# A change to a kernel

A Trainium2 kernel in raw Bass. Each change is traced through the code before it is run; then its result is given, and at the end why.

## The inputs

From the reference program:

~~~python
kernel_name = 'mk_early_fusion_d1_tok_img512_r4_6033d2'
~~~

The reference program's inputs, by name, type and shape:

~~~text
x: float32 [64, 3, 224, 224]
txt: float32 [64, 128, 128]
L0_tok_W: float32 [128, 2352]
L0_tok_b: float32 [128]
L0_tok_class_token: float32 [1, 128]
L0_tok_pos_embed: float32 [65, 128]
L0_attn_W_qkv: float32 [128, 256]
L0_attn_gn_qkv_scale: float32 [256]
L0_attn_gn_qkv_bias: float32 [256]
L0_attn_rel_emb: float32 [32, 511]
L0_attn_gn_out_scale: float32 [128]
L0_attn_gn_out_bias: float32 [128]
L0_ffn_Wg: float32 [128, 8]
L0_ffn_W1: float32 [8, 128, 512]
L0_ffn_b1: float32 [8, 512]
L0_ffn_W2: float32 [8, 512, 128]
L0_ffn_b2: float32 [8, 128]
~~~

## The kernel

This version passes the check below. Parts that the changes do not touch are left out, as marked.

~~~python
from contextlib import ExitStack
import concourse.bass as bass
from concourse import mybir
F32 = mybir.dt.float32
F32R = mybir.dt.float32r
BF16 = mybir.dt.bfloat16
ACT = mybir.ActivationFunctionType
ALU = mybir.AluOpType
AX = mybir.AxisListType.X
P = 128
B, C_IN, IMG = 64, 3, 224
NP_, PATCH = 8, 28
NPATCH = NP_ * NP_
ROWS = C_IN * PATCH
TXT = 128
L = 1 + NPATCH + TXT
PAIRS = B // 2
T2 = 2 * L
H, HD, DK = 8, 16, 8
BH = 2 * H
OCT = 25
LP = 8 * OCT
RW = 2 * L - 1
GRP = 4
NG = (OCT + GRP - 1) // GRP
JC = [(0, 128), (128, L - 128)]
E, FF = 8, 512
NF = E * FF // P
RING = 8
LAG = 4
SUM_LAG = 2
GT = [(0, 97), (97, 97), (194, 96), (290, 96)]
GW = 97
GO = [0, GW, 2 * GW, 3 * GW]
LN_EPS, GN_EPS = 1e-5, 1e-4
NB0 = 2
XT = 4
NT0 = B // NB0
QS0 = PATCH // 4
NTOK = NB0 * NPATCH
X_ALL = 16 * C_IN * NB0
EMBED_FIRST = 9
TOK0 = 6
CO = {}
_at = 0
for _n, _w in (("ident", P), ("ones", P), ("cen", P), ("g8", P), ("g4", P), ("head", 2 * P), ("mask_h", H), ("mask_r", 8), ("mask_q", 8), ("place", HD + HD + HD)):
    CO[_n] = (_at, _w)
    _at += _w
NCONST = _at
EARLY = "st1 txt nb1 xt1 proj gmean gvar gaff nqk swap nv".split()
FIRST = ["cls", "clsv"] + EARLY
OUTPUT = "w2t ot otr ocopy".split()
SCHEDULE = (
    "qs0 ~grow ~w2t vt ~w2t am0 log0 am1 ~w2t qs1 log1 ~w2t qs2 am2 log2 qs3 log3 ~ot am3 log4 log5 ~hres ~bcast log6 log7 qs4 ~xin hkeep log8 log9 log10 ~otr log11 log12 txt tr0 ~a st1 tr1 ~a rel0 ~a tr2 rel1 nb1 tr3 inv rel2 tr4 rel3 tr5 rel4 ~ocopy tr6 xt1 rel5 ~a c rel6 proj pv0 rec0 gmean c pv1 rec1 gvar place0 place1 C gaff c omean c c C C nqk ovar C c C C oaff onorm C oh2 c swap mean2 C var2 nv top C c gate C C c c c c c c c gate2 c c"
).split()
STEPS = [s for s in SCHEDULE if s in ("~a", "~A")] + [s for s in SCHEDULE if s in ("c", "C")]
AHEAD = sum(s in ("~a", "~A") for s in STEPS)
BY_DVE = [f for f, s in enumerate(STEPS) if s in ("~A", "C")]
BY_POOL = [f for f, s in enumerate(STEPS) if s in ("~a", "c")]
assert len(STEPS) == NF and SCHEDULE.count("~w2t") == LAG and AHEAD <= LAG
assert all(f < NF - SUM_LAG for f in BY_DVE)
FILLS = (OCT + 1) // 2
QS = (0, 5, 10, 15, 20, OCT)
AM = (0, 7, 13, 19, OCT)
LOGS = 4
def piece_of(cuts, i):
    o = min(2 * i + 1, OCT - 1)
    return sum(o >= c for c in cuts[1:])
def is_first(t):
    return isinstance(t, int) and t == 0
def resident(nc, ctx):
    sb = lambda n, s: ctx.enter_context(nc.sbuf_tensor(n, s, F32))
    return dict(
        con=sb("con", [P, NCONST]),
        wq_z=sb("wq_z", [P, H * DK]),
        wk_z=sb("wk_z", [P, H * DK]),
        wv_s=sb("wv_s", [P, P]),
        vec=sb("vec", [P, 16]),
        pos_t=sb("pos_t", [P, P]),
        b_bc=sb("b_bc", [P, P]),
        wg_s=sb("wg_s", [P, E]),
        b1_s=sb("b1_s", [P, NF]),
        b2_s=sb("b2_s", [P, E]),
        rv=sb("rv", [P, (LP + P) * HD]),
        w2_s=sb("w2_s", [P, NF, P]),
        rw=sb("rw", [P, RW]),
        rv_in=ctx.enter_context(nc.semaphore("rv_in")),
        w2_in=ctx.enter_context(nc.semaphore("w2_in")),
        const_in=ctx.enter_context(nc.semaphore("const_in")))
N_CONST = 16 * (15 + 8)
def fused_block(nc, arr, tok_scratch, u_scratch, g_scratch, out, R):
    with ExitStack() as ctx:
        sb = lambda n, s, d=F32: ctx.enter_context(nc.sbuf_tensor(n, s, d))
        sem = lambda n: ctx.enter_context(nc.semaphore(n))
        txt, w1 = arr["txt"], arr["w1"]
        con, wq_z, wk_z, wv_s, vec, pos_t, b_bc, wg_s, b1_s, b2_s, rv, w2_s, rw = (
            R[n] for n in "con wq_z wk_z wv_s vec pos_t b_bc wg_s b1_s b2_s rv w2_s rw".split())
        K = {n: con[:, a:a + w] for n, (a, w) in CO.items()}
        ident, ones, g8, g4 = K["ident"], K["ones"], K["g8"], K["g4"]
        b2x2 = sb("b2x2", [P, 1])
        half = sb("half", [P, 4])
# ... lines 102 to 110 left out
        t2 = sb("t2", [P, 2 * LP])
        e2 = sb("e2", [P, 2 * LP])
        q_f, q_mix = (sb(n, [P, 7 * 32]) for n in ("q_f", "q_mix"))
        k_f, k_sw = (sb(n, [P, LP]) for n in ("k_f", "k_sw"))
        st, st_o = sb("st", [P, 4, 6]), sb("st_o", [P, 2, 6])
        mv, mv_o = sb("mv", [P, 4, 2]), sb("mv_o", [P, 2, 2])
        gst, gst_o = (sb(n, [P, 7, 4]) for n in ("gst", "gst_o"))
        a_rep = sb("a_rep", [P, BH, LP])
        mx = sb("mx", [P, 32])
        sm = sb("sm", [P, 2, 32])
        inv = sb("inv", [P, OCT, 8])
# ... lines 122 to 132 left out
        ratio = sb("ratio", [P, T2])
        hres = sb("hres", [P, T2])
        o_s = sb("o_s", [P, 4, P])
        arena = sb("arena", [P, 2 * RING * T2 + 3 * OCT * P + OCT * P // 2 + OCT * L])
        used = 0
        def part(n):
            nonlocal used
            used += n
            return arena[:, used - n:used]
        ring = part(2 * RING * T2)
        gelu1, gelu2 = (ring[:, i * RING * T2:(i + 1) * RING * T2].rearrange("p (f l) -> p f l", l=T2) for i in range(2))
        w1_st = [ring[:, i * 4 * FF:(i + 1) * 4 * FF] for i in range(2)]
        q_bd = part(OCT * P // 2).rearrange("p (o b r) -> p o b r", b=H, r=8)
        a_bd, *pr = (part(OCT * P).rearrange("p (o b r) -> p o b r", b=BH, r=8) for _ in range(3))
        lp = part(OCT * L).rearrange("p (o l) -> p o l", l=L)
        wm = lp[:, :, 0:P].rearrange("p o (b r) -> p o b r", r=8)
        wt = arena[:, 0:PATCH * P].rearrange("p (s c) -> p s c", c=P)
# ... lines 150 to 152 left out
        bank = [ctx.enter_context(nc.psum_tensor(f"bank{i}", [P, 512], F32)) for i in range(8)]
        zb, yb, lg, pv, misc = bank[0:2], bank[2], bank[3:5], bank[5:7], bank[7]
        lt = bank[3:7]
        LN = {"2": (pv[0], t1, t2, rs2)}
        names = """w1_in w1_hi_ready w1_split setup_dve setup_pool setup_act tok_in txt_t h_ready kbn kmv_done kve krstd knb xk_ready xk_t x1 cls_c cls_cc cls_sq cls_v cls_ve cls_rstd qk_ready v_ready
            bn mv_ready gmean gspread gvar gve grstd affine_part affine norm exchanged q_spread a_spread a_masked u_out log_ready max_done log_done
            vt v_copied tr_ready tr0_copied tr1_copied wm_done pv_done pv_ready inv_part inv_ready rec_done o_part obn omv omean ospread ovar ove orstd oaff_part oaffine
            onorm h2_ready logits top_done dl_ready e_ready e1_ready gap_ready p1_part p1_ready gates_t gate_rows g_out p1_bc e_bc rstd_t rstd_rows r_out
            xp_done ffn_in xh_done gtmp otmp rel_ready z_ready z2_done g_done hres_done h_kept pool_sum dve_sum w2_done ot_ready o_t os_ready out_done""".split()
        S = {n: sem(n) for n in names}
# ... lines 163 to 171 left out
        GS, GB, OS, OB, CL = vec[:, 0:4], vec[:, 4:8], vec[:, 8:9], vec[:, 9:10], vec[:, 11:12]
        V2 = lambda t: t[:, 0:T2]
        block = ctx.enter_context(nc.Block())
        def steps(slot, s0, s1):
            return xt[slot].rearrange("p (n s) -> p s n", s=PATCH)[:, s0:s1, :]
        def first_pair(i, attend):
            if EMBED_FIRST <= i < EMBED_FIRST + len(FIRST):
                attend(FIRST[i - EMBED_FIRST], 0)
        def embed_done(eng):
            eng.wait_ge(S["x_used"], 4 * NT0)
# ... lines 182 to 206 left out
        def turns(eng, attend, mlp, end, setup=lambda: None):
            embed_done(eng)
            turn(attend, mlp, end, None, None, 0, 1, setup)
            turn(attend, mlp, end, None, 0, 1, 2)
            with eng.Fori(0, PAIRS - 3) as k:
                turn(attend, mlp, end, k, k + 1, k + 2, k + 3)
            turn(attend, mlp, end, PAIRS - 3, PAIRS - 2, PAIRS - 1, None)
            turn(attend, mlp, end, PAIRS - 2, PAIRS - 1, None, None)
            turn(attend, mlp, end, PAIRS - 1, None, None, None)
        def sum_wait(eng, f, n):
            if f < 0 and is_first(n):
                return
            who, name = (BY_DVE, "dve_sum") if f % NF in BY_DVE else (BY_POOL, "pool_sum")
            eng.wait_ge(S[name], n * len(who) + who.index(f % NF) + 1 - (len(who) if f < 0 else 0))
        def ring_wait(eng, sem_, f, n):
            eng.wait_ge(sem_, n * NF + f + 1)
        @block.sync
        def _(sp):
            def tokens(t, spread_free=lambda: None):
                sp.dma_start(hk[:, 0, :], tok_scratch[bass.ds(t * P, P), :]).then_inc(S["tok_in"], 16)
                spread_free()
                sp.dma_start(hk[:, 1:3, :], txt[bass.ds(t * 2, 2), :, :].rearrange("b t c -> t b c")).then_inc(S["tok_in"], 16)
            def repeat(dst, row, done):
                sp.dma_start(dst, row[0:T2].unsqueeze(0).broadcast_to([P, T2])).then_inc(done, 16)
            def repeat_gates(t):
                sp.wait_ge(S["gate_rows"], t + 1)
                sp.dma_start(g_scratch[0:2, :].rearrange("g (k p) -> (g k) p", k=4), gate_row[:, :]).then_inc(S["g_out"], 16)
                if not is_first(t):
                    sp.wait_ge(S["ffn_in"], t * 2)
                sp.wait_ge(S["g_out"], t * 16 + 16)
                repeat(g_bc[:, 1, :], g_scratch[1, :], S["p1_bc"])
                repeat(g_bc[:, 0, :], g_scratch[0, :], S["e_bc"])
            def spread(t):
                sp.wait_ge(S["norm"], t * 4 + 2)
                for src, x in enumerate((k_f, q_f)):
                    sp.dma_start(u_scratch[src, :, :, :].rearrange("d b i -> b d i"), x[:, 0:LP]).then_inc(S["u_out"], 16)
                sp.wait_ge(S["u_out"], t * 32 + 32)
                sp.dma_start(a_rep[:, :, :], u_scratch[:, :, :, :].rearrange("s d b i -> (s d) (b i)").unsqueeze(1)
                             .broadcast_to([2 * DK, 8, BH * LP])).then_inc(S["a_spread"], 16)
            def store(n):
                sp.wait_ge(S["os_ready"], n * 2 + 4)
                for k, (a, w) in enumerate(GT):
                    sp.dma_start(out[bass.ds(n * T2 + a, w), :], o_s[0:w, k, :]).then_inc(S["out_done"], 16)
            def load(i):
                for b in range(NB0):
                    for c in range(C_IN):
                        src = arr["x"][i * NB0 + b, c, :, :].rearrange("(y r) w -> r y w", r=PATCH)
                        dst = xt[i % XT][c * PATCH:(c + 1) * PATCH, b * NP_ * IMG:(b + 1) * NP_ * IMG]
                        sp.dma_start(dst.rearrange("r (y w) -> r y w", w=IMG), src).then_inc(x_in[i % XT], 16)
# ... lines 256 to 302 left out
        def _(pe):
            mm = nc.tensor.matmul
            def w2_step(f, n):
                if f == 0:
                    pe.wait_ge(S["os_ready"], n * 2 + 2)
                    pe.wait_ge(S["w2_in"], 16)
                sum_wait(pe, f, n)
                mm(yb[:, 0:T2], w2_s[:, f, :], gelu1[:, f % RING, :], start=(f == 0), stop=(f == NF - 1)).then_inc(S["w2_done"], 1)
# ... lines 311 to 324 left out
            def end(s, n, f):
                if s == "w2t":
                    w2_step(f, n)
                elif s == "otr":
                    pe.wait_ge(S["ot_ready"], n + 1)
                    for k, (a, w) in enumerate(GT):
                        i = nc.tensor.transpose(yb[0:w, k * P:(k + 1) * P], osum[:, a:a + w], ident)
                    i.then_inc(S["o_t"], 1)
            def mean_of(t):
                pe.wait_ge(S["h2_ready"], t * 2 + 2)
                mm(LN["2"][0][:, 0:T2], K["cen"], h2[:, :], start=True, stop=True).then_inc(S["mean2"], 1)
            def var_of(t):
                ps, _, sq, _ = LN["2"]
                pe.wait_ge(S["square2"], t + 1)
                for i, a in enumerate(GO):
                    m = mm(ps[0:GW, i:i + 1], sq[:, a:a + GW], ones[:, 0:1], start=True, stop=True)
                m.then_inc(S["var2"], 1)
                for i, a in enumerate(GO):
                    m = mm(pv[1][0:GW, 8 * i:8 * i + 8], t1[:, a:a + GW], wg_s[:, :], start=True, stop=True)
                m.then_inc(S["logits"], 1)
            def turn_rows(x, done):
                for k in range(3):
                    i = nc.tensor.transpose(misc[:, k * P:(k + 1) * P], x[:, k, :], ident)
                i.then_inc(done, 1)
            def transpose_v(t):
                pe.wait_ge(S["norm"], t * 4 + 4)
                for b in range(2):
                    for c, (j0, jn) in enumerate(JC):
                        i = nc.tensor.transpose(misc[0:jn, (2 * b + c) * P:(2 * b + c + 1) * P],
                                                e2[:, b * L + j0:b * L + j0 + jn], ident)
                i.then_inc(S["vt"], 1)
            def attend(s, t):
# ... lines 357 to 390 left out
                elif s[:3] == "log":
                    n = int(s[3:])
                    both = range(n, min(n + 2, FILLS)) if n % 2 == 0 else ()
                    for i in both:
                        if i == 0 or piece_of(QS, i) > piece_of(QS, i - 1):
                            pe.wait_ge(S["q_spread"], t * (len(QS) - 1) + piece_of(QS, i) + 1)
                        if i == 0 or piece_of(AM, i) > piece_of(AM, i - 1):
                            pe.wait_ge(S["a_masked"], t * (len(AM) - 1) + piece_of(AM, i) + 1)
                        if i >= LOGS:
                            pe.wait_ge(S["log_done"], t * FILLS + i - LOGS + 1)
                        for k in range(2 if 2 * i + 1 < OCT else 1):
                            o = 2 * i + k
                            mm(lt[(i + 2) % LOGS][:, k * 256:k * 256 + L], a_bd[:, o, :, :], rw[:, 192 - 8 * o:192 - 8 * o + L], start=(k == 0), stop=False, skip_group_check=True)
                    for k in range(2):
                        for i in both:
                            for half in range(2):
                                rows = slice(64 * half, 64 * half + 64)
                                to = 64 * (half ^ (i % 2))
                                if 2 * i + k < OCT:
                                    m = mm(lt[(i + 2) % LOGS][to:to + 64, k * 256:k * 256 + L], q_bd[rows, 2 * i + k, :, :], (k_sw if i % 2 else k_f)[rows, 0:L],
                                           start=False, stop=True, skip_group_check=True, tile_position=(64 * half, to))
                                    if half == 1 and (k == 1 or 2 * i + 1 == OCT):
                                        m.then_inc(S["log_ready"], 1)
                elif s[:2] == "tr":
                    g = int(s[2])
                    octs = range(g * GRP, min(OCT, (g + 1) * GRP))
                    for c, (j0, jn) in enumerate(JC):
                        if g == 0:
                            pe.wait_ge(S["log_done"], t * FILLS + FILLS - 2 + c)
                        else:
                            pe.wait_ge(S[f"tr{c}_copied"], t * NG + g)
# ... lines 422 to 425 left out
                elif s in ("pv0", "pv1"):
# ... lines 427 to 432 left out
                    for e in range(2):
                        for c, (j0, jn) in enumerate(JC):
                            for j in range(H // 2):
                                hh = 2 * j + e
                                m = mm(pv[b][32 * j:32 * j + 32, 0:LP], v_pad[b][0:jn, c, hh, :],
                                       pr[c][0:jn, :, H * b + hh, :], start=False,
                                       stop=False, skip_group_check=True, tile_position=(0, 32 * j))
                    m.then_inc(S["pv_done"], 1)
                elif s[:3] == "rel":
# ... lines 442 to 451 left out
                    for o in octs:
                        for c, (j0, jn) in enumerate(JC):
                            w = (8 * o + (0 if c else P)) * HD
                            for half in range(2):
                                m = mm(pv[g % 2][64 * half:64 * half + 64, (o - octs[0]) * 64:(o - octs[0]) * 64 + 64],
                                       rv[0:jn, w + 64 * half:w + 64 * half + 64], pr[c][0:jn, o, :, 4 * half:4 * half + 4],
                                       start=(c == 0), stop=(c == 1), skip_group_check=True, tile_position=(0, 64 * half))
                    m.then_inc(S["rel_ready"], 1)
                elif s in ("place0", "place1"):
# ... lines 461 to 480 left out
            def embed(i):
                if i >= 2:
                    pe.wait_ge(S["tok_copied"], i - 1)
                for s in range(PATCH):
                    if s % QS0 == 0:
                        who, piece = divmod(s // QS0, 2)
                        pe.wait_ge(S[("act_packed", "dve_packed")[who]], 2 * i + piece + 1)
                    m = mm(zb[i % 2][:, 0:P], xs[:, s, :], wt[:, s, :], start=(s == 0), stop=(s == PATCH - 1))
                    if s % QS0 == QS0 - 1:
                        m.then_inc(S["x_used"], 1)
            def ready():
                pe.wait_ge(S["w1_split"], 2)
                pe.wait_ge(S["tok_copied"], NT0)
# ... lines 494 to 502 left out
        def _(dve):
            v = nc.vector
            def carry_wait(k):
                v.memset(wait_slot[:, k:k + 1], 0.0)
            def mlp(f, n):
                dve.wait_ge(S["z_ready"], n * NF + f + 1)
                sum_wait(dve, f - RING, n)
                v.tensor_tensor(gelu2[:, f % RING, :], zb[f % 2][:, 0:T2], ratio[:, :], ALU.mult).then_inc(S["z2_done"], 1)
                if f - SUM_LAG in BY_DVE:
                    k = (f - SUM_LAG) % RING
                    dve.wait_ge(S["g_done"], n * (2 * NF) + 2 * (f - SUM_LAG) + 2)
                    v.tensor_tensor(gelu1[:, k, :], gelu1[:, k, :], gelu2[:, k, :], ALU.add).then_inc(S["dve_sum"], 1)
            def end(s, n, _f):
                if s == "ot":
                    dve.wait_ge(S["w2_done"], n * NF + NF + RING)
                    dve.wait_ge(S["hres_done"], n + 1)
                    v.tensor_tensor(osum[:, :], yb[:, 0:T2], hres[:, :], ALU.add).then_inc(S["ot_ready"], 1)
                elif s == "ocopy":
                    dve.wait_ge(S["o_t"], n + 1)
                    dve.wait_ge(S["out_done"], n * 64 + 64)
                    v.tensor_copy(o_s[0:GW, 0:2, :], yb[0:GW, 0:2 * P].rearrange("p (k c) -> p k c", k=2)).then_inc(S["os_ready"], 1)
                    v.tensor_copy(o_s[0:96, 2:4, :], yb[0:96, 2 * P:4 * P].rearrange("p (k c) -> p k c", k=2)).then_inc(S["os_ready"], 1)
            def center(t):
                ps, delta, sq, rs = LN["2"]
                dve.wait_ge(S["mean2"], t + 1)
                v.tensor_copy(V2(delta), ps[:, 0:T2]).then_inc(S["delta2"], 1)
                dve.wait_ge(S["delta2"], t + 1)
                v.tensor_tensor(sq[:, 0:4 * GW], delta[:, 0:4 * GW], delta[:, 0:4 * GW], ALU.mult).then_inc(S["square2"], 1)
            def from_rows(dst, done):
                v.tensor_copy(dst[:, :, 1:1 + NPATCH], misc[:, 0:P].rearrange("p (b l) -> p b l", b=2)).then_inc(done, 1)
                v.tensor_copy(dst[:, :, 1 + NPATCH:], misc[:, P:3 * P].rearrange("p (b l) -> p b l", b=2)).then_inc(done, 1)
            def group_spread(m, stats, gs, psum, ready, tmp, done, t):
                gm, dm, d2, spread = (gs[:, i, 0:m] for i in range(4))
                dve.wait_ge(ready, t + 1)
                v.tensor_copy(gm, psum)
                v.tensor_tensor(dm, stats[:, 0:m, 0], psum, ALU.subtract).then_inc(tmp, 1)
                dve.wait_ge(tmp, t * 2 + 1)
                v.tensor_tensor(d2, dm, dm, ALU.mult).then_inc(tmp, 1)
                dve.wait_ge(tmp, t * 2 + 2)
                v.tensor_tensor(spread, d2, stats[:, 0:m, 1], ALU.add).then_inc(done, 1)
            def group_affine(m, gs, rstd, part, done, scale, bias, t):
                gm, _, d2, _, rs, sc, bi = (gs[:, i, 0:m] for i in range(7))
                dve.wait_ge(rstd, t + 1)
                v.tensor_tensor(sc, scale, rs, ALU.mult).then_inc(part, 1)
                dve.wait_ge(part, t * 2 + 1)
                v.tensor_tensor(d2, gm, sc, ALU.mult).then_inc(part, 1)
                dve.wait_ge(part, t * 2 + 2)
                v.tensor_tensor(bi, bias, d2, ALU.subtract).then_inc(done, 1)
            def inverse_out(b, t):
                dve.wait_ge(S["pv_done"], t * 2 + b + 1)
                v.tensor_copy(t2[:, b * LP:b * LP + L], pv[b][:, 256:256 + L]).then_inc(S["rec_done"], 1)
            def attend(s, t):
# ... lines 555 to 609 left out
                elif s == "gvar":
                    dve.wait_ge(S["gvar"], t + 1)
                    v.tensor_scalar(gst[:, 4, :], lg[1][:, 0:4], GN_EPS, None, ALU.add).then_inc(S["gve"], 1)
                elif s == "gaff":
                    group_affine(4, gst, S["grstd"], S["affine_part"], S["affine"], GS, GB, t)
                elif s[:2] == "am":
                    o0, o1 = AM[int(s[2]):int(s[2]) + 2]
                    if s == "am0":
                        dve.wait_ge(S["a_spread"], t * 16 + 16)
                    v.tensor_tensor(a_bd[:, o0:o1, :, :],
                                    a_rep[:, :, 8 * o0:8 * o1].rearrange("p b (o r) -> p o b r", r=8),
                                    K["mask_q"].unsqueeze(1).unsqueeze(1).broadcast_to([P, o1 - o0, BH, 8]),
                                    ALU.mult).then_inc(S["a_masked"], 1)
                elif s[:3] == "log":
                    i = int(s[3:])
                    w = 2 if 2 * i + 1 < OCT else 1
                    src = lt[(i + 2) % LOGS][:, :].rearrange("p (k x) -> p k x", k=2)[:, 0:w, 0:L]
                    dve.wait_ge(S["log_ready"], t * FILLS + i + 1)
                    v.tensor_reduce(mx[:, 2 * i:2 * i + w], src, AX, ALU.max, negate=True).then_inc(S["max_done"], 1)
                elif s[:2] == "tr":
                    g = int(s[2])
                    w = min(OCT, (g + 1) * GRP) - g * GRP
                    dve.wait_ge(S["tr_ready"], t * 2 * NG + 2 * g + 1)
                    v.tensor_copy(pr[0][:, g * GRP:g * GRP + w, :, :].rearrange("p o b r -> p (o b r)"),
                                  lg[0][:, 0:w * P]).then_inc(S["tr0_copied"], 1)
                elif s == "inv":
                    dve.wait_ge(S["log_done"], t * FILLS + FILLS)
                    v.reciprocal(sm[:, 1, 0:OCT], sm[:, 0, 0:OCT]).then_inc(S["inv_part"], 1)
                    dve.wait_ge(S["inv_part"], t + 1)
                    v.tensor_tensor(inv[:, :, :], sm[:, 1, 0:OCT].unsqueeze(2).broadcast_to([P, OCT, 8]),
# ... lines 640 to 709 left out
            def pack(i):
                for piece in range(2):
                    if i:
                        dve.wait_ge(S["x_used"], 4 * (i - 1) + piece + 3)
                    dve.wait_ge(x_in[i % XT], (i // XT + 1) * X_ALL)
                    s = (2 + piece) * QS0
                    v.tensor_copy(xs[0:ROWS, s:s + QS0, :], steps(i % XT, s, s + QS0)).then_inc(S["dve_packed"], 1)
            def finish_tokens(i):
                o = tok_s[:, i % 2, :]
                dve.wait_ge(S["x_used"], 4 * i + 4)
                if i >= 2:
                    dve.wait_ge(tok_out[i % 2], 16 * (i // 2))
                v.tensor_tensor(o, zb[i % 2][:, 0:P], b_bc[:, :], ALU.add).then_inc(S["tok_added"], 1)
                dve.wait_ge(S["tok_added"], i + 1)
                v.tensor_tensor(o, o, pos_t[:, :], ALU.mult).then_inc(S["tok_copied"], 1)
# ... lines 725 to 743 left out
            def split_w1():
                for piece in range(2):
                    dve.wait_ge(S["w1_hi_ready"], piece + 1)
                    a = slice(2048 * piece, 2048 * piece + 2048)
                    v.tensor_tensor(w1_lo[:, a], w1_st[piece], w1_hi[:, a].bitcast(F32), ALU.subtract).then_inc(S["w1_split"], 1)
# ... lines 749 to 759 left out
        def _(act):
            a = nc.scalar.activation
            def mlp(f, n):
                act.wait_ge(S["z2_done"], n * NF + f + 1)
                ring_wait(act, S["w2_done"], f, n)
                a(gelu1[:, f % RING, :], zb[f % 2][:, 0:T2], ACT.Gelu, bias=b1_s[:, f:f + 1]).then_inc(S["g_done"], 1)
                a(gelu2[:, f % RING, :], gelu2[:, f % RING, :], ACT.Gelu, bias=b1_s[:, f:f + 1]).then_inc(S["g_done"], 1)
            def copy_v(t):
                act.wait_ge(S["vt"], t + 1)
                if not is_first(t):
                    act.wait_ge(S["pv_done"], t * 2)
                for b in range(2):
                    for c, (j0, jn) in enumerate(JC):
                        blk = v_pad[b][0:jn, c, :, :].rearrange("p h n -> p (h n)")
                        dst = bass.AP(tensor=blk.tensor, offset=blk.offset, ap=[list(blk.ap[0]), [64, H // 2], [32 + HD, 2], [1, HD]])
                        a(dst, misc[0:jn, (2 * b + c) * P:(2 * b + c + 1) * P].rearrange("p (j e d) -> p j e d", j=H // 2, e=2),
                          ACT.Copy).then_inc(S["v_copied"], 1)
            def attend(s, t):
# ... lines 778 to 783 left out
                elif s == "nqk":
                    act.wait_ge(S["affine"], t + 1)
                    for k, dst in enumerate((q_f, k_f)):
                        a(dst[:, 0:L], misc[:, 256 * k:256 * k + L], ACT.Identity,
                          bias=bi[:, k:k + 1], scale=sc[:, k:k + 1]).then_inc(S["norm"], 1)
                elif s == "swap":
                    act.wait_ge(S["norm"], t * 4 + 2)
                    if not is_first(t):
                        act.wait_ge(S["log_ready"], t * FILLS)
                    a4 = lambda x: x.rearrange("p (m e x) -> p m e x", e=2, x=16)
                    a(a4(q_mix[:, :])[:, :, 0, :], a4(q_f[:, :])[:, :, 0, :], ACT.Copy).then_inc(S["exchanged"], 1)
                    for b in range(2):
                        here, there = slice(64 * b, 64 * b + 64), slice(64 - 64 * b, 128 - 64 * b)
                        a(a4(q_mix[there, :])[:, 0:6, 1, :], a4(q_f[here, :])[:, 0:6, 1, :], ACT.Copy).then_inc(S["exchanged"], 1)
                        a(k_sw[there, 0:L], k_f[here, 0:L], ACT.Copy).then_inc(S["exchanged"], 1)
                elif s == "nv":
                    for b in range(2):
                        a(e2[:, b * L:(b + 1) * L], lg[0][:, b * L:(b + 1) * L], ACT.Identity,
                          bias=bi[:, 2 + b:3 + b], scale=sc[:, 2 + b:3 + b]).then_inc(S["norm"], 1)
                elif s == "vt":
                    copy_v(t)
                elif s == "hkeep":
                    if not is_first(t):
                        act.wait_ge(S["hres_done"], t)
                    a(h2[:, :], h[:, :, :].rearrange("p b l -> p (b l)"), ACT.Copy).then_inc(S["h_kept"], 1)
                elif s[:3] == "log":
                    i = int(s[3:])
                    w = 2 if 2 * i + 1 < OCT else 1
                    if i == 0 and not is_first(t):
                        act.wait_ge(S["pv_ready"], t * 2)
                    act.wait_ge(S["max_done"], t * FILLS + i + 1)
                    for k in range(w):
                        o = 2 * i + k
                        m = a(lp[:, o, 0:L], lt[(i + 2) % LOGS][:, k * 256:k * 256 + L], ACT.Exp, bias=mx[:, o:o + 1],
                              accum_out=sm[:, 0, o:o + 1])
                    m.then_inc(S["log_done"], 1)
                elif s[:2] == "tr":
                    g, jn = int(s[2]), JC[1][1]
                    w = min(OCT, (g + 1) * GRP) - g * GRP
                    act.wait_ge(S["tr_ready"], t * 2 * NG + 2 * g + 2)
                    a(pr[1][0:jn, g * GRP:g * GRP + w, :, :].rearrange("p o b r -> p (o b r)"),
                      lg[1][0:jn, 0:w * P], ACT.Copy).then_inc(S["tr1_copied"], 1)
                elif s == "onorm":
                    act.wait_ge(S["oaffine"], t + 1)
                    for b in range(2):
                        bs = slice(b * LP, b * LP + L)
                        a(t2[:, bs], t1[:, bs], ACT.Identity, bias=gst_o[:, 6, b:b + 1], scale=gst_o[:, 5, b:b + 1]).then_inc(S["onorm"], 1)
                elif s == "xin":
                    act.wait_ge(S["xp_done"], t + 1)
                    a(x_hi[:, :], V2(t2), ACT.Copy).then_inc(S["xh_done"], 1)
            for dst, src in [(R["con"][:, :], arr["consts"]), (R["wq_z"][:, :], arr["wq"]), (R["wk_z"][:, :], arr["wk"]),
# ... lines 835 to 837 left out
                             (R["b2_s"][:, :], arr["b2"])]:
                act.dma_start(dst, src).then_inc(R["const_in"], 16)
            for r in range(8):
                c0 = 126 - r
                act.dma_start(R["rw"][r:P - 7 + r:8, :], arr["rel_rev"][:, c0:c0 + RW]).then_inc(R["const_in"], 16)
            def pack(i):
                for piece in range(2):
                    if i:
                        act.wait_ge(S["x_used"], 4 * (i - 1) + piece + 1)
                    act.wait_ge(x_in[i % XT], (i // XT + 1) * X_ALL)
                    s = piece * QS0
                    a(xs[0:ROWS, s:s + QS0, :], steps(i % XT, s, s + QS0), ACT.Copy).then_inc(S["act_packed"], 1)
            def store_tokens(i):
                act.wait_ge(S["tok_copied"], i + 1)
                act.dma_start(tok_scratch[i * P:(i + 1) * P, :], tok_s[:, i % 2, :]).then_inc(tok_out[i % 2], 16)
            def round_w1():
                act.wait_ge(S["w1_in"], 32)
                for piece in range(2):
                    a(w1_hi[:, 2048 * piece:2048 * piece + 2048], w1_st[piece], ACT.Copy).then_inc(S["w1_hi_ready"], 1)
# ... lines 857 to 868 left out
        def _(pool):
            g = nc.gpsimd
            def gelu_sum(f, n):
                pool.wait_ge(S["g_done"], n * (2 * NF) + 2 * f + 2)
                g.tensor_tensor(gelu1[:, f % RING, :], gelu1[:, f % RING, :], gelu2[:, f % RING, :], ALU.add).then_inc(S["pool_sum"], 1)
            def mlp(f, n):
                if f - SUM_LAG in BY_POOL:
                    gelu_sum(f - SUM_LAG, n)
            def end(s, n, f):
                if s == "w2t" and f >= NF - SUM_LAG:
                    gelu_sum(f, n)
            def rsqrt(x, ready, done, t):
                pool.wait_ge(ready, t + 1)
                g.tensor_tensor(x, x, half[0:x.shape[0], 0:1].broadcast_to(list(x.shape)), ALU.pow).then_inc(done, 1)
            def attend(s, t):
# ... lines 884 to 890 left out
                    rsqrt(gst[:, 4, :], S["gve"], S["grstd"], t)
                elif s == "ovar":
                    rsqrt(gst_o[:, 4, 0:2], S["ove"], S["orstd"], t)
                elif s[:2] == "qs":
                    o0, o1 = QS[int(s[2]):int(s[2]) + 2]
                    if s == "qs0":
                        pool.wait_ge(S["exchanged"], t * 5 + 5)
                        if not is_first(t):
                            pool.wait_ge(S["log_ready"], t * FILLS)
                    g.tensor_tensor(q_bd[:, o0:o1, :, :],
                                    q_mix[:, 8 * o0:8 * o1].rearrange("p (o r) -> p o r", r=8).unsqueeze(2).broadcast_to([P, o1 - o0, H, 8]),
                                    K["mask_h"].unsqueeze(1).unsqueeze(3).broadcast_to([P, o1 - o0, H, 8]), ALU.mult).then_inc(S["q_spread"], 1)
                elif s == "gate":
                    pool.wait_ge(S["dl_ready"], t + 1)
                    g.tensor_tensor(ep[0:GW, 0:4], half[0:GW, 1:2].broadcast_to([GW, 4]), dl[0:GW, 0:4], ALU.pow).then_inc(S["e_ready"], 1)
            g.memset(wt[64:P, :, :], 0.0).then_inc(S["wt_zeroed"], 1)
            g.memset(xs[64:P, 0:PATCH // 2, :], 0.0).then_inc(S["zeroed"], 1)
            pool.wait_ge(S["setup_dve"], 5)
            pool.wait_ge(S["const_in"], N_CONST)
            for i in range(NT0):
                first_pair(i, attend)
            turns(pool, attend, mlp, end)
def build(nc, a, out):
    tok_scratch = nc.dram_tensor("tok_scratch", (B * NPATCH, P), F32, kind="Internal").ap()
    u_scratch = nc.dram_tensor("u_scratch", (2, DK, BH, LP), F32, kind="Internal").ap()
    g_scratch = nc.dram_tensor("g_scratch", (3, 4 * GW), F32, kind="Internal").ap()
    with ExitStack() as ctx:
        R = resident(nc, ctx)
        fused_block(nc, a, tok_scratch, u_scratch, g_scratch, out.rearrange("b l c -> (b l) c"), R)
def shape_constants(np):
    c = np.zeros((P, NCONST), np.float32)
    p = np.arange(P)
    def put(name, value):
        a, w = CO[name]
        c[:, a:a + w] = value
    put("ident", np.eye(P))
    put("ones", 1.0 / P)
    put("head", (p[:, None, None] // 8 == 8 * np.arange(2)[None, :, None] + p[None, None] // HD).reshape(P, -1))
    put("cen", np.eye(P) - 1.0 / P)
    put("g8", (p[:, None] // 8 == p[None] // 8) / 8.0)
    put("g4", (p[:, None] // 4 == p[None] // 4) / 4.0)
    put("mask_h", p[:, None] % 64 // DK == np.arange(H)[None])
    put("mask_r", p[:, None] // HD == np.arange(8)[None])
    put("mask_q", p[:, None] % 8 == np.arange(8)[None])
    w = np.zeros((P, 3 * HD))
    w[:, HD:2 * HD] = p[:, None] % HD == np.arange(HD)[None]
    put("place", w)
    return c
def kernel(**inputs):
# ... lines 940 to 945 left out
    def gn_columns(v):
        q, k, val = (v.reshape(H, 2 * HD)[:, s].reshape(-1) for s in parts)
        return [np.concatenate([q, q]), np.concatenate([k, k]), val, val]
# ... lines 949 to 964 left out
    aps = {k[3:]: nc.dram_tensor(k, v.shape, mybir.dt.from_np(v.dtype), kind="ExternalInput").ap() for k, v in arrays.items()}
    out = nc.dram_tensor("out", (B, L, P), F32, kind="ExternalOutput").ap()
# ... lines 967 to 969 left out
~~~

## The check

Each version is built for the chip and then run in the instruction-level simulator with its race detector on. The run must end, and the outputs must be finite and agree with the reference within bounds. A version can fail by a data race, a semaphore race, a deadlock, NaN or inf, wrong values, a read of memory that it has not written, or a refusal by the build. The simulator fills memory that was never written with NaN and refuses most reads of bytes that still belong to an earlier tile. The race detector takes semaphore waits and drains, with what follows from them, as order. Queue order serves between TensorE's matmuls and transposes, except in the row-tile case below; on another engine it does not order a compute instruction's write after an earlier compute instruction's read, whatever the distance. It also counts as data races, when nothing orders them, two engines on one PSUM bank and 32-partition quadrant, reads included; two matmuls from different row tiles of one tiling mode into one bank and quadrant; and two Pool instructions in which different Q7 cores both read or both write the same 16 partitions, the cores being counted from each operand's start partition. A wait on an engine's compute instruction covers its earlier compute instructions. Most reads of SBUF or PSUM bytes last written under another tensor's name are refused, padding included.

## Change 1, to the kernel above

~~~diff
--- before.py
+++ after.py
@@ -20,7 +20,8 @@
 BH = 2 * H
 OCT = 25
 LP = 8 * OCT
-RW = 2 * L - 1
+RW = 2 * L + 3
+LH = 4 * (OCT + 1)
 GRP = 4
 NG = (OCT + GRP - 1) // GRP
 JC = [(0, 128), (128, L - 128)]
@@ -43,15 +44,15 @@
 TOK0 = 6
 CO = {}
 _at = 0
-for _n, _w in (("ident", P), ("ones", P), ("cen", P), ("g8", P), ("g4", P), ("head", 2 * P), ("mask_h", H), ("mask_r", 8), ("mask_q", 8), ("place", HD + HD + HD)):
+for _n, _w in (("ident", P), ("ones", P), ("cen", P), ("g8", P), ("g4", P), ("head", 2 * P), ("mask_h", H), ("mask_r", 8), ("mask_q", 8), ("mask_i", 4), ("place", HD + HD + HD)):
     CO[_n] = (_at, _w)
     _at += _w
 NCONST = _at
-EARLY = "st1 txt nb1 xt1 proj gmean gvar gaff nqk swap nv".split()
+EARLY = "st1 txt nb1 xt1 proj gmean gvar gaff nqk halve swap nv".split()
 FIRST = ["cls", "clsv"] + EARLY
 OUTPUT = "w2t ot otr ocopy".split()
 SCHEDULE = (
-    "qs0 ~grow ~w2t vt ~w2t am0 log0 am1 ~w2t qs1 log1 ~w2t qs2 am2 log2 qs3 log3 ~ot am3 log4 log5 ~hres ~bcast log6 log7 qs4 ~xin hkeep log8 log9 log10 ~otr log11 log12 txt tr0 ~a st1 tr1 ~a rel0 ~a tr2 rel1 nb1 tr3 inv rel2 tr4 rel3 tr5 rel4 ~ocopy tr6 xt1 rel5 ~a c rel6 proj pv0 rec0 gmean c pv1 rec1 gvar place0 place1 C gaff c omean c c C C nqk ovar C c C C oaff onorm C oh2 c swap mean2 C var2 nv top C c gate C C c c c c c c c gate2 c c"
+    "qs0 ~grow ~w2t vt ~w2t am0 log0 am1 ~w2t qs1 log1 ~w2t qs2 am2 log2 qs3 log3 ~ot am3 log4 log5 ~hres ~bcast log6 log7 qs4 ~xin hkeep log8 log9 log10 ~otr log11 log12 txt tr0 ~a st1 tr1 ~a rel0 ~a tr2 rel1 nb1 tr3 inv rel2 tr4 rel3 tr5 rel4 ~ocopy tr6 xt1 rel5 ~a c rel6 proj pv0 rec0 gmean c pv1 rec1 gvar place0 place1 C gaff c omean c c C C nqk halve ovar C c C C oaff onorm C oh2 c swap mean2 C var2 nv top C c gate C C c c c c c c c gate2 c c"
 ).split()
 STEPS = [s for s in SCHEDULE if s in ("~a", "~A")] + [s for s in SCHEDULE if s in ("c", "C")]
 AHEAD = sum(s in ("~a", "~A") for s in STEPS)
@@ -111,11 +112,13 @@
         t2 = sb("t2", [P, 2 * LP])
         e2 = sb("e2", [P, 2 * LP])
         q_f, q_mix = (sb(n, [P, 7 * 32]) for n in ("q_f", "q_mix"))
-        k_f, k_sw = (sb(n, [P, LP]) for n in ("k_f", "k_sw"))
+        k_f = sb("k_f", [P, 7 * 32])
+        k_sw = sb("k_sw", [P, LP])
+        u_f = sb("u_f", [P, 2, 2, LH])
         st, st_o = sb("st", [P, 4, 6]), sb("st_o", [P, 2, 6])
         mv, mv_o = sb("mv", [P, 4, 2]), sb("mv_o", [P, 2, 2])
         gst, gst_o = (sb(n, [P, 7, 4]) for n in ("gst", "gst_o"))
-        a_rep = sb("a_rep", [P, BH, LP])
+        a_rep = sb("a_rep", [P, BH, LH])
         mx = sb("mx", [P, 32])
         sm = sb("sm", [P, 2, 32])
         inv = sb("inv", [P, OCT, 8])
@@ -133,7 +136,7 @@
         ratio = sb("ratio", [P, T2])
         hres = sb("hres", [P, T2])
         o_s = sb("o_s", [P, 4, P])
-        arena = sb("arena", [P, 2 * RING * T2 + 3 * OCT * P + OCT * P // 2 + OCT * L])
+        arena = sb("arena", [P, max(2 * RING * T2 + 3 * OCT * P + OCT * L, PATCH * (P + NTOK * (1 + XT)))])
         used = 0
         def part(n):
             nonlocal used
@@ -142,8 +145,9 @@
         ring = part(2 * RING * T2)
         gelu1, gelu2 = (ring[:, i * RING * T2:(i + 1) * RING * T2].rearrange("p (f l) -> p f l", l=T2) for i in range(2))
         w1_st = [ring[:, i * 4 * FF:(i + 1) * 4 * FF] for i in range(2)]
-        q_bd = part(OCT * P // 2).rearrange("p (o b r) -> p o b r", b=H, r=8)
-        a_bd, *pr = (part(OCT * P).rearrange("p (o b r) -> p o b r", b=BH, r=8) for _ in range(3))
+        q_bd = part(OCT * P // 2).rearrange("p (m h r) -> p m h r", h=H, r=4)
+        a_bd = part(OCT * P // 2).rearrange("p (o b r) -> p o b r", b=BH, r=4)
+        pr = [part(OCT * P).rearrange("p (o i e h r) -> p o i e h r", i=2, e=2, h=H, r=4) for _ in range(2)]
         lp = part(OCT * L).rearrange("p (o l) -> p o l", l=L)
         wm = lp[:, :, 0:P].rearrange("p o (b r) -> p o b r", r=8)
         wt = arena[:, 0:PATCH * P].rearrange("p (s c) -> p s c", c=P)
@@ -155,7 +159,7 @@
         lt = bank[3:7]
         LN = {"2": (pv[0], t1, t2, rs2)}
         names = """w1_in w1_hi_ready w1_split setup_dve setup_pool setup_act tok_in txt_t h_ready kbn kmv_done kve krstd knb xk_ready xk_t x1 cls_c cls_cc cls_sq cls_v cls_ve cls_rstd qk_ready v_ready
-            bn mv_ready gmean gspread gvar gve grstd affine_part affine norm exchanged q_spread a_spread a_masked u_out log_ready max_done log_done
+            bn mv_ready gmean gspread gvar gve grstd affine_part affine norm exchanged halved q_spread a_spread a_masked u_out log_ready max_done log_done
             vt v_copied tr_ready tr0_copied tr1_copied wm_done pv_done pv_ready inv_part inv_ready rec_done o_part obn omv omean ospread ovar ove orstd oaff_part oaffine
             onorm h2_ready logits top_done dl_ready e_ready e1_ready gap_ready p1_part p1_ready gates_t gate_rows g_out p1_bc e_bc rstd_t rstd_rows r_out
             xp_done ffn_in xh_done gtmp otmp rel_ready z_ready z2_done g_done hres_done h_kept pool_sum dve_sum w2_done ot_ready o_t os_ready out_done""".split()
@@ -237,12 +241,14 @@
                 repeat(g_bc[:, 1, :], g_scratch[1, :], S["p1_bc"])
                 repeat(g_bc[:, 0, :], g_scratch[0, :], S["e_bc"])
             def spread(t):
-                sp.wait_ge(S["norm"], t * 4 + 2)
-                for src, x in enumerate((k_f, q_f)):
-                    sp.dma_start(u_scratch[src, :, :, :].rearrange("d b i -> b d i"), x[:, 0:LP]).then_inc(S["u_out"], 16)
-                sp.wait_ge(S["u_out"], t * 32 + 32)
-                sp.dma_start(a_rep[:, :, :], u_scratch[:, :, :, :].rearrange("s d b i -> (s d) (b i)").unsqueeze(1)
-                             .broadcast_to([2 * DK, 8, BH * LP])).then_inc(S["a_spread"], 16)
+                for half in range(2):
+                    sp.wait_ge(S["halved"], t * 4 + 2 * half + 2)
+                    for src in range(2):
+                        sp.dma_start(u_scratch[half, src, :, :, :].rearrange("d b i -> b d i"), u_f[:, half, src, :]).then_inc(S["u_out"], 16)
+                sp.wait_ge(S["u_out"], t * 64 + 64)
+                for half in range(2):
+                    sp.dma_start(a_rep[64 * half:64 * half + 64, :, :], u_scratch[half, :, :, :, :].rearrange("s d b i -> (s d) (b i)").unsqueeze(0)
+                                 .broadcast_to([4, 2 * DK, BH * LH])).then_inc(S["a_spread"], 16)
             def store(n):
                 sp.wait_ge(S["os_ready"], n * 2 + 4)
                 for k, (a, w) in enumerate(GT):
@@ -398,16 +404,27 @@
                             pe.wait_ge(S["a_masked"], t * (len(AM) - 1) + piece_of(AM, i) + 1)
                         if i >= LOGS:
                             pe.wait_ge(S["log_done"], t * FILLS + i - LOGS + 1)
-                        for k in range(2 if 2 * i + 1 < OCT else 1):
-                            o = 2 * i + k
-                            mm(lt[(i + 2) % LOGS][:, k * 256:k * 256 + L], a_bd[:, o, :, :], rw[:, 192 - 8 * o:192 - 8 * o + L], start=(k == 0), stop=False, skip_group_check=True)
+                        mm(lt[(i + 2) % LOGS][:, 0:1], ident, K["place"][:, 0:1], start=True, stop=False, skip_group_check=True)
+                    for k in range(2):
+                        for half in range(2):
+                            for img in range(2):
+                                for i in both:
+                                    o = 2 * i + (k ^ (i % 2))
+                                    rh = half ^ (o % 2)
+                                    if o < OCT:
+                                        rows = slice(64 * half, 64 * half + 64)
+                                        to = 64 * img + 32 * rh
+                                        at = 256 * (o % 2)
+                                        x0 = 196 - 8 * o - 4 * rh
+                                        mm(lt[(i + 2) % LOGS][to:to + 32, at:at + L], a_bd[rows, o, 8 * img:8 * img + 8, :], rw[rows, x0:x0 + L],
+                                           start=False, stop=False, skip_group_check=True, tile_position=(64 * half, to))
                     for k in range(2):
                         for i in both:
                             for half in range(2):
                                 rows = slice(64 * half, 64 * half + 64)
                                 to = 64 * (half ^ (i % 2))
                                 if 2 * i + k < OCT:
-                                    m = mm(lt[(i + 2) % LOGS][to:to + 64, k * 256:k * 256 + L], q_bd[rows, 2 * i + k, :, :], (k_sw if i % 2 else k_f)[rows, 0:L],
+                                    m = mm(lt[(i + 2) % LOGS][to:to + 64, k * 256:k * 256 + L], q_bd[rows, 4 * i + 2 * k:4 * i + 2 * k + 2, :, :], (k_sw if i % 2 else k_f)[rows, 0:L],
                                            start=False, stop=True, skip_group_check=True, tile_position=(64 * half, to))
                                     if half == 1 and (k == 1 or 2 * i + 1 == OCT):
                                         m.then_inc(S["log_ready"], 1)
@@ -435,7 +452,7 @@
                             for j in range(H // 2):
                                 hh = 2 * j + e
                                 m = mm(pv[b][32 * j:32 * j + 32, 0:LP], v_pad[b][0:jn, c, hh, :],
-                                       pr[c][0:jn, :, H * b + hh, :], start=False,
+                                       pr[c][0:jn, :, b, :, hh, :], start=False,
                                        stop=False, skip_group_check=True, tile_position=(0, 32 * j))
                     m.then_inc(S["pv_done"], 1)
                 elif s[:3] == "rel":
@@ -454,7 +471,7 @@
                             w = (8 * o + (0 if c else P)) * HD
                             for half in range(2):
                                 m = mm(pv[g % 2][64 * half:64 * half + 64, (o - octs[0]) * 64:(o - octs[0]) * 64 + 64],
-                                       rv[0:jn, w + 64 * half:w + 64 * half + 64], pr[c][0:jn, o, :, 4 * half:4 * half + 4],
+                                       rv[0:jn, w + 64 * half:w + 64 * half + 64], pr[c][0:jn, o, :, half, :, :],
                                        start=(c == 0), stop=(c == 1), skip_group_check=True, tile_position=(0, 64 * half))
                     m.then_inc(S["rel_ready"], 1)
                 elif s in ("place0", "place1"):
@@ -615,10 +632,10 @@
                 elif s[:2] == "am":
                     o0, o1 = AM[int(s[2]):int(s[2]) + 2]
                     if s == "am0":
-                        dve.wait_ge(S["a_spread"], t * 16 + 16)
+                        dve.wait_ge(S["a_spread"], t * 32 + 32)
                     v.tensor_tensor(a_bd[:, o0:o1, :, :],
-                                    a_rep[:, :, 8 * o0:8 * o1].rearrange("p b (o r) -> p o b r", r=8),
-                                    K["mask_q"].unsqueeze(1).unsqueeze(1).broadcast_to([P, o1 - o0, BH, 8]),
+                                    a_rep[:, :, 4 * o0:4 * o1].rearrange("p b (o r) -> p o b r", r=4),
+                                    K["mask_i"].unsqueeze(1).unsqueeze(1).broadcast_to([P, o1 - o0, BH, 4]),
                                     ALU.mult).then_inc(S["a_masked"], 1)
                 elif s[:3] == "log":
                     i = int(s[3:])
@@ -630,7 +647,7 @@
                     g = int(s[2])
                     w = min(OCT, (g + 1) * GRP) - g * GRP
                     dve.wait_ge(S["tr_ready"], t * 2 * NG + 2 * g + 1)
-                    v.tensor_copy(pr[0][:, g * GRP:g * GRP + w, :, :].rearrange("p o b r -> p (o b r)"),
+                    v.tensor_copy(pr[0][:, g * GRP:g * GRP + w, :, :, :, :].rearrange("p o i e h r -> p (o i e h r)"),
                                   lg[0][:, 0:w * P]).then_inc(S["tr0_copied"], 1)
                 elif s == "inv":
                     dve.wait_ge(S["log_done"], t * FILLS + FILLS)
@@ -821,7 +838,7 @@
                     g, jn = int(s[2]), JC[1][1]
                     w = min(OCT, (g + 1) * GRP) - g * GRP
                     act.wait_ge(S["tr_ready"], t * 2 * NG + 2 * g + 2)
-                    a(pr[1][0:jn, g * GRP:g * GRP + w, :, :].rearrange("p o b r -> p (o b r)"),
+                    a(pr[1][0:jn, g * GRP:g * GRP + w, :, :, :, :].rearrange("p o i e h r -> p (o i e h r)"),
                       lg[1][0:jn, 0:w * P], ACT.Copy).then_inc(S["tr1_copied"], 1)
                 elif s == "onorm":
                     act.wait_ge(S["oaffine"], t + 1)
@@ -838,8 +855,8 @@
                              (R["b2_s"][:, :], arr["b2"])]:
                 act.dma_start(dst, src).then_inc(R["const_in"], 16)
             for r in range(8):
-                c0 = 126 - r
-                act.dma_start(R["rw"][r:P - 7 + r:8, :], arr["rel_rev"][:, c0:c0 + RW]).then_inc(R["const_in"], 16)
+                c0 = 122 - r % 4
+                act.dma_start(R["rw"][16 * r:16 * r + 16, :], arr["rel_rev"][:, c0:c0 + RW]).then_inc(R["const_in"], 16)
             def pack(i):
                 for piece in range(2):
                     if i:
@@ -891,15 +908,25 @@
                     rsqrt(gst[:, 4, :], S["gve"], S["grstd"], t)
                 elif s == "ovar":
                     rsqrt(gst_o[:, 4, 0:2], S["ove"], S["orstd"], t)
+                elif s == "halve":
+                    pool.wait_ge(S["norm"], t * 4 + 2)
+                    if not is_first(t):
+                        pool.wait_ge(S["u_out"], t * 64)
+                    quads = lambda x: x[:, :].rearrange("p (m e r) -> p m e r", e=4, r=4)[:, 0:13, :, :]
+                    to = lambda half, src: u_f[:, half, src, :].rearrange("p (m e r) -> p m e r", e=2, r=4)
+                    for src, x in enumerate((k_f, q_f)):
+                        g.tensor_copy(to(0, src), quads(x)[:, :, 0:4:3, :]).then_inc(S["halved"], 1)
+                    for src, x in enumerate((k_f, q_f)):
+                        g.tensor_copy(to(1, src), quads(x)[:, :, 1:3, :]).then_inc(S["halved"], 1)
                 elif s[:2] == "qs":
                     o0, o1 = QS[int(s[2]):int(s[2]) + 2]
                     if s == "qs0":
                         pool.wait_ge(S["exchanged"], t * 5 + 5)
                         if not is_first(t):
                             pool.wait_ge(S["log_ready"], t * FILLS)
-                    g.tensor_tensor(q_bd[:, o0:o1, :, :],
-                                    q_mix[:, 8 * o0:8 * o1].rearrange("p (o r) -> p o r", r=8).unsqueeze(2).broadcast_to([P, o1 - o0, H, 8]),
-                                    K["mask_h"].unsqueeze(1).unsqueeze(3).broadcast_to([P, o1 - o0, H, 8]), ALU.mult).then_inc(S["q_spread"], 1)
+                    g.tensor_tensor(q_bd[:, 2 * o0:2 * o1, :, :],
+                                    q_mix[:, 8 * o0:8 * o1].rearrange("p (m r) -> p m r", r=4).unsqueeze(2).broadcast_to([P, 2 * (o1 - o0), H, 4]),
+                                    K["mask_h"].unsqueeze(1).unsqueeze(3).broadcast_to([P, 2 * (o1 - o0), H, 4]), ALU.mult).then_inc(S["q_spread"], 1)
                 elif s == "gate":
                     pool.wait_ge(S["dl_ready"], t + 1)
                     g.tensor_tensor(ep[0:GW, 0:4], half[0:GW, 1:2].broadcast_to([GW, 4]), dl[0:GW, 0:4], ALU.pow).then_inc(S["e_ready"], 1)
@@ -912,7 +939,7 @@
             turns(pool, attend, mlp, end)
 def build(nc, a, out):
     tok_scratch = nc.dram_tensor("tok_scratch", (B * NPATCH, P), F32, kind="Internal").ap()
-    u_scratch = nc.dram_tensor("u_scratch", (2, DK, BH, LP), F32, kind="Internal").ap()
+    u_scratch = nc.dram_tensor("u_scratch", (2, 2, DK, BH, LH), F32, kind="Internal").ap()
     g_scratch = nc.dram_tensor("g_scratch", (3, 4 * GW), F32, kind="Internal").ap()
     with ExitStack() as ctx:
         R = resident(nc, ctx)
@@ -925,13 +952,14 @@
         c[:, a:a + w] = value
     put("ident", np.eye(P))
     put("ones", 1.0 / P)
-    put("head", (p[:, None, None] // 8 == 8 * np.arange(2)[None, :, None] + p[None, None] // HD).reshape(P, -1))
+    put("head", (p[:, None, None] // 64 * 8 + p[:, None, None] % 32 // 4 == 8 * np.arange(2)[None, :, None] + p[None, None] // HD).reshape(P, -1))
     put("cen", np.eye(P) - 1.0 / P)
     put("g8", (p[:, None] // 8 == p[None] // 8) / 8.0)
     put("g4", (p[:, None] // 4 == p[None] // 4) / 4.0)
     put("mask_h", p[:, None] % 64 // DK == np.arange(H)[None])
     put("mask_r", p[:, None] // HD == np.arange(8)[None])
-    put("mask_q", p[:, None] % 8 == np.arange(8)[None])
+    put("mask_q", p[:, None] // 32 % 2 * 4 + p[:, None] % 4 == np.arange(8)[None])
+    put("mask_i", p[:, None] // 16 % 4 == np.arange(4)[None])
     w = np.zeros((P, 3 * HD))
     w[:, HD:2 * HD] = p[:, None] % HD == np.arange(HD)[None]
     put("place", w)
~~~

### Trace

1. The diff in order.
   - `RW` goes 385 to 389; `LH = 4 * 26 = 104`.
   - `mask_i`, 4 columns, joins the constants.
   - `halve` enters `EARLY` and the schedule after `nqk`.
   - `k_f` widens to 224 columns. `u_f` [P,2,2,104] is new. `a_rep` shrinks to [P,16,104].
   - `arena` is resized; `q_bd`, `a_bd` and `pr` are re-shaped.
   - Semaphore `halved` is new.
   - `spread` makes four stores and two loads, counted in `u_out` and `a_spread`.
   - The PE `log` step puts the relative term in 64-row, 32-column tiles in banks 3..6, after a one-column `ident` matmul.
   - The `pv` and `rel` reads of `pr`, the `am`, `tr` and `qs` shapes, the `rw` load, `u_scratch`, `head` and `mask_q` follow the new row order.

2. Schedule and `halve`. `EARLY` has 12 names and `FIRST` 14, so indices 9..22 fit within `NT0` = 32. STEPS counts only `c`, `C`, `~a`, `~A`, so its assert is untouched. Pool's `halve` waits `norm >= 4t+2`, which ACT raises in `nqk`. That needs `affine`, whose `rsqrt` on Pool comes earlier in Pool's queue. No cycle shows.

3. What does `halve` read? `quads` takes 13 blocks of 16, columns 0..207 of `k_f` and `q_f`. `nqk` writes 0..192. `q_f` was already read to column 207 by `swap`. Columns 193..199 of `k_f` were read by the old store, so a left-out setup line writes them. Whether that line reaches 200..207 is not printed, so this stays open.

4. `halved` and `u_out` counts. Pool raises `halved` four times per pair, half 0 first. `sp.wait_ge(S["halved"], t * 4 + 2 * half + 2)` asks for 2 then 4 at t=0, and 4t+4 at the last. Four stores give `u_out` 64 per pair; SP waits 64t+64 and Pool's rewrite of `u_f` waits `t * 64`. Both are full totals with no later store in flight, so no other increment meets them. Two loads give `a_spread` 32, matching `t * 32 + 32`.

5. Is `k_f` overwritten while Pool still reads it? ACT's next `nqk` waits `affine`, from DVE. DVE earlier waited `a_spread`, which follows `u_out`, which follows `halved`. This chain also orders `a_rep` and `u_scratch` reuse. Closed.

6. Row mapping. For even o, half 0 holds e=0 (rh=0); for odd o it holds e=3 (rh=1). Half 1 holds e=1 (rh=1) and e=2 (rh=0). That is `rh = half ^ (o % 2)`. Each half's index is 4(2m+e') = 4o, as `am` slices it. `a_rep` partition 64*half+16*i+(s,d) agrees with `mask_i` and with `rw[16 * r:16 * r + 16]`.

7. Columns of `rw`. Old: 126-r+192-8o = 318-8o-r. New: 122-r+196-8o-4rh = 318-(8o+4rh+r). These agree. The widest read is 196+193 = 389 = RW, and the lowest start at o=24, rh=1 is 0. The source end is 122+389 = 511, as it was with 126+385.

8. Output row order. The relative term lands at 64*img+32*rh+4h+r. `q_bd[rows, 4i+2k:4i+2k+2]` lays out 32*rh+4h+r in 64 rows; the two agree. `head` (p//64*8 + p%32//4) and `mask_q` (4*(p//32%2)+p%4) match. `pr[..., b, :, hh, :]` restores 8o+4e+r, and `pr[:, o, :, half]` gives the old image, head, row order.

9. The first matmul writes column 0 with `place[:, 0:1]`, which is zero, with `start=True`. The Trainium skill's PSUM page says such a matmul clears the bits of the whole bank in the written quadrants. Column 0 then adds to zero, and other columns overwrite on first touch. At o=24 (i=12) only one image pair and one `at` exist; o=25 is skipped by `o < OCT`. Values hold.

10. Arena: the parts sum to 6176+1600+1600+6400+4825 = 20601; the embed term is 28*768 = 21504. Both are below the old 22201. `a_rep` sheds 6144 bytes per partition against 1664 for `u_f` and under 200 elsewhere, so space does not grow.

11. Row tiles in the new PE loop. Question: does one bank and quadrant receive both row tiles of one mode? Take n=0, i=0 (bank `lt[2]`) and i=1 (`lt[3]`), all in 64-row, 32-column tiles.
   - k=0, half=0: i=0, o=0, rh=0, to 0 then 64; i=1, o=3, rh=1, to 32 then 96.
   - k=0, half=1: i=0, o=0, rh=1, to 32 then 96; i=1, o=3, rh=0, to 0 then 64.
   - k=1, half=0: i=0, o=1, rh=1, to 32 then 96; i=1, o=2, rh=0.
   - k=1, half=1: i=0, o=1, rh=0, to 0 then 64.

12. So in `lt[2]`, quadrant 1 (to=32) is written from row tile 64 at k=0 half=1, and four matmuls later from row tile 0 at k=1 half=0. The columns differ (0..192 and 256..448), but bank and quadrant are the same. Quadrants 0, 2 and 3 repeat the pattern.

13. Does something order them? No wait stands inside the k, half, img, i loops; the only waits precede them. No full-row matmul intervenes, since the `ident` ones were issued before. Queue order does not serve across row tiles. The Trainium skill's PSUM page quotes that different row tiles may not access one bank at the same time, with software owing the synchronisation, and reports error or wrong sums on one bank and quadrant.

14. Was this so before? The old relative matmul used all 128 rows. The product `to = 64 * (half ^ (i % 2))` ties each quadrant of a bank to one half for both k, and reuse of a bank four fills later keeps i's parity. The old code never mixed row tiles there. A middle fill pair (i=6,7) behaves as i=0,1; at i=12 alone, only o=24 exists and no mix occurs.

15. Operand legality. The tile position (64*half, to) matches operand start partitions 0/64 and output starts 0/32/64/96. Pool's `halve` and the `qs` product touch SBUF only. All Pool operands start at partition 0, so the cores' shares coincide.

16. Weighing. Addressing, counts and values hold as far as printed; the `k_f` padding is possible trouble only. The row-tile mix in step 12 occurs in the first log step of the first pair and on every later full fill, with no wait between. The forecast is a data race on a PSUM bank and quadrant. The remaining doubt is how strictly the detector treats two such matmuls four apart.

Verdict before the run: it fails with a data race (chance of passing: 27 in 100).

### Result

The version failed with a data race.

~~~text
PsumBankConflict: PSUM bank conflict (core 0): PE WRITE(bank5) and the earlier PE WRITE(bank5) both use PSUM bank 5, partitions 32-63, and nothing orders them: the earlier instruction is PE instruction #922 and engine PE is only synchronized with PE instructions through #911. PSUM collision: two Tensor Engine matmuls from different row tiles (stationary operands at SBUF partitions 64 and 0, tiling mode 64x32) write the same PSUM bank quadrant (partitions 32-63 and 32-63) without ordering. The PE array runs different row tiles of one tiling mode concurrently; on trn2 this is NRT error 1004 (PSUM_COLLISION) at 4 or more fp32 columns per matmul and silently wrong sums at 1-2 columns.
Prior Instruction I-1598 :  PE Matmult out=[dt.float32@bank5_set+16384:[[512, 32], [1, 193]]] in=[dt.float32@rw_set+25088:[[389, 64], [1, 193]], dt.float32@arena_set+1384032:[[21504, 64], [1, 32]]] start_tensor_calc=False stop_tensor_calc=False tile_size=(64, 32) tile_position=(64, 32) 
Current Instruction I-1602 :  PE Matmult out=[dt.float32@bank5_set+16640:[[512, 32], [1, 193]]] in=[dt.float32@rw_set+184:[[389, 64], [1, 193]], dt.float32@arena_set+7840:[[21504, 64], [1, 32]]] start_tensor_calc=False stop_tensor_calc=False tile_size=(64, 32) tile_position=(0, 32) 
~~~

## Trying a fix

Steps 11 to 13 found this fault: writes into `lt[2]` quadrant 1 from row tiles 64 and 0. They are bank5, partitions 32-63, I-1598 and I-1602. `rh = half ^ (o % 2)` swaps tiles between octs. Storing and reading quad `2 * o + half` in each half ties each quadrant to one tile.

~~~diff
--- before.py
+++ after.py
@@ -411,5 +411,5 @@
                                 for i in both:
                                     o = 2 * i + (k ^ (i % 2))
-                                    rh = half ^ (o % 2)
+                                    rh = half
                                     if o < OCT:
                                         rows = slice(64 * half, 64 * half + 64)
@@ -916,7 +916,7 @@
                     to = lambda half, src: u_f[:, half, src, :].rearrange("p (m e r) -> p m e r", e=2, r=4)
                     for src, x in enumerate((k_f, q_f)):
-                        g.tensor_copy(to(0, src), quads(x)[:, :, 0:4:3, :]).then_inc(S["halved"], 1)
+                        g.tensor_copy(to(0, src), quads(x)[:, :, 0:4:2, :]).then_inc(S["halved"], 1)
                     for src, x in enumerate((k_f, q_f)):
-                        g.tensor_copy(to(1, src), quads(x)[:, :, 1:3, :]).then_inc(S["halved"], 1)
+                        g.tensor_copy(to(1, src), quads(x)[:, :, 1:4:2, :]).then_inc(S["halved"], 1)
                 elif s[:2] == "qs":
                     o0, o1 = QS[int(s[2]):int(s[2]) + 2]
~~~

Quadrants 0 and 2 now take the relative term only from row tile 0, and 1 and 3 only from 64. Oct o still sits at column 4o of `u_f`, `x0` still spans 0 to 196, and output rows, counts and space stay the same. The following 64x64 matmuls use another tiling mode and keep their old parity. The main risks are a later race that the first stop hid and wrong values in left-out lines. Chance of passing: 82 in 100.

The patched version passed the check.

The run confirms that with `rh = half` and even and odd quads stored apart, counts and values hold; no chip ran the patched version. It cures the fault and adds no wait. It gives up part of the change's spread over column tiles: `half` 0 now writes only column tiles 0 and 64, and paired fills no longer alternate between column tiles. No other printed place shows the same mix.

## Why change 1 failed

The rule, from the Trainium skill's PSUM page, is that matmuls from different row tiles of one tiling mode may not be in flight together on one bank and quadrant, and that software must keep them apart. By the check, queue order does not do so. Before the change, full-row relative matmuls and the parity in `to = 64 * (half ^ (i % 2))` protected these lines. A chip would likely be harmed: the page gives error 1004 at 4 or more columns, and these write 193 (not run).

The trace in hindsight. Step 15's "All Pool operands start at partition 0" holds for the `halve` and `qs` operands, but not for the unchanged set-up memsets of `wt[64:P, :, :]` and `xs[64:P, 0:PATCH // 2, :]`, which start at partition 64; the verdict does not rest on it. Steps 11 to 13 decided the case and hold, and so does step 14's reason why the earlier kernel was safe.

Step 16's doubt about the detector's strictness is settled: it reports a pair four matmuls apart. Step 3 left the `k_f` padding open; the patched version still reads columns 0..207 and passed, so no such fault exists in the simulator.

To carry over. When a full-row matmul is split into row tiles, list for each PSUM bank and 32-partition quadrant which row tile writes it on every trip. Different columns and queue order do not separate two row tiles of one tiling mode.
